# A change to a kernel

A Trainium2 kernel in raw Bass. Each change is traced through the code before it is run; then its result is given, and at the end why.

## The inputs

The reference program's inputs, by name, type and shape:

~~~text
L0_attn_x: float32 [8, 256, 128]
L0_attn_gamma: float32 [128]
L0_attn_beta: float32 [128]
L0_attn_w_qkv: float32 [384, 128]
L0_ffn_wq: float32 [128, 128]
L0_ffn_wk: float32 [32, 128]
L0_ffn_wv: float32 [32, 128]
L0_ffn_wo: float32 [128, 128]
L0_ffn_q_gain: float32 [16]
L0_ffn_k_gain: float32 [4]
L0_ffn_fc_s1: float32 [8, 128, 64]
L0_ffn_fc_s2: float32 [8, 512, 64]
L0_ffn_fc_mix: float32 [8, 512, 128]
L0_ffn_fc_logits: float32 [8]
L0_ffn_pj_s1: float32 [8, 512, 64]
L0_ffn_pj_s2: float32 [8, 128, 64]
L0_ffn_pj_mix: float32 [8, 128, 512]
L0_ffn_pj_logits: float32 [8]
~~~

## The kernel

This version passes the check below. Parts that the changes do not touch are left out, as marked.

~~~python
from contextlib import ExitStack
import concourse.bass as bass
from concourse import mybir
F32 = mybir.dt.float32
BF16 = mybir.dt.bfloat16
U32 = mybir.dt.uint32
ALU = mybir.AluOpType
ACT = mybir.ActivationFunctionType
AX_X = mybir.AxisListType.X
P = 128
BATCH, SEQ, E = 8, 256, 128
HEADS, KV_HEADS, D = 16, 4, 8
GROUPS, QUADS = 4, 4
STRIP = 32
STRIPS = SEQ // STRIP
STREAMS = 4
TURNS = BATCH // STREAMS
TILES = SEQ // P
NHT = TILES * (HEADS + KV_HEADS)
ROWS = 3 * STRIP
MROWS = ROWS + QUADS
HID, BLK, BANK, TOPK = 512, 64, 8, 2
NB_IN = {"fc": E // BLK, "pj": HID // BLK}
# ... lines 24 to 27 left out
for _name, _width in (("ident", P), ("perm", P), ("mask_s", STRIP), ("mask_st", STRIP), ("quad", QUADS),
                      ("ones_bd", STRIP), ("negsel", P), ("cos", TILES * D), ("sin", TILES * D), ("ones", BLK)):
# ... lines 30 to 38 left out
def prob_units():
    units = []
    for a, b in ((0, None), (1, 7), (2, 6), (3, 5)):
        for g in (0, 2):
            unit = [(a, g, 2, 0)]
            if b is not None:
                unit.append((b, g, 2, 2 * (SEQ - STRIP * a)))
            units.append(unit)
    units.append([(4, 0, 4, 0)])
# ... lines 48 to 60 stand in the diff
             + [(5 + t, e, s) for t, e, s in _SPLIT],
    "middle": [(0, "pe", "perm"), (1, "dve", "residual"), (1, "dve", "ln_stats"), (1, "pool", "ln_root"), (2, "dve", "ln_out"),
               (2, "act", "squares"), (3, "dve", "rms_var"), (3, "pool", "rms_root"), (4, "dve", "rms_hat"), (4, "pe", "tr"),
               (5, "act", "xt"), (5, "pe", "proj_tok"), (6, "act", "tok_copy"), (6, "pe", "proj_v"), (7, "act", "vbd"),
               (7, "dve", "head_sums"), (7, "pool", "head_root"), (11, "dve", "head_norm"), (11, "pool", "rope_cos"),
               (12, "dve", "rope_sin"), (12, "pool", "rope_add"), (13, "pe", "tr_qk")]
              + [(14 + t, e, s) for t, e, s in _SPLIT],
    "end": [(0, "pe", "wo"), (1, "dve", "residual"), (1, "act", "squares"), (1, "pool", "sum2"), (2, "dve", "rms_var"),
            (2, "pool", "rms_root"), (3, "dve", "rms_hat"), (3, "pe", "tr"), (4, "act", "xt"), (4, "pe", "fc0"),
            (5, "act", "relu0"), (5, "pool", "square0"), (5, "pe", "fc1"), (6, "act", "relu1"), (6, "pool", "square1"),
            (7, "pe", "pj"), (8, "dve", "last_sum"), (8, "dve", "ln_stats"), (8, "pool", "ln_root"), (9, "dve", "ln_out"),
# ... lines 72 to 78 stand in the diff
    def __init__(self, chains, maxima, products):
        self.maxima, self.products = maxima, products
        steps = [(start + t, n, i, engine, step, (kind, q)) for n, (start, kind, q) in enumerate(chains)
                 for i, (t, engine, step) in enumerate(CHAINS[kind])]
        self.steps = sorted(steps, key=lambda s: s[:3])
        self.ticks = max([self.steps[-1][0] + 1] + [start + NS + 2 for start, _ in maxima])
        self.count, self.use, taken, used = {}, {}, {}, [0, 0]
        for _, _, _, _, step, key in self.steps:
            taken[step] = taken.get(step, 0) + 1
            self.count[step, key] = taken[step]
            if step in FRONT_STEPS:
                bank = sum(used) % 2
                used[bank] += 1
                self.use[step, key] = (bank, used[bank])
# ... lines 93 to 106 stand in the diff
    return STRIP * (s + 1)
def queries_of(s):
    return SEQ - STRIP * s
def build(nc, io, out):
    with ExitStack() as ctx:
# ... lines 112 to 117 left out
        front = psum("front", [P, 2, 512])
        score = psum("score", [P, S_RING, 512])
        score_t = psum("score_t", [P, T_RING, 512])
        pv_bank = psum("pv_bank", [P, 512])
        cst = sb("cst", [P, CONST_COLS])
        def const(name):
            return cst[:, CONSTS[name][0]:CONSTS[name][1]]
# ... lines 125 to 128 left out
        mask_s = sb("mask_s", [P, STRIP], BF16)
        mask_st = sb("mask_st", [P, STRIP], BF16)
# ... lines 131 to 139 left out
        w_fc = sb("w_fc", [P, HID])
        w_pj = sb("w_pj", [P, 4, P])
        minus_half = sb("minus_half", [P, NHT])
        k_bd = [[sb(f"k_bd{q}_{n}", [MROWS, GROUPS * STRIPS, P], BF16) for n in range(2)] for q in range(STREAMS)]
        v_bd = [sb(f"v_bd{q}", [P, STRIPS, GROUPS, STRIP]) for q in range(STREAMS)]
# ... lines 145 to 159 left out
        S = streams()
        parts = sb("parts", [P, 3, 2 * SEQ], BF16)
        qk_res = sb("qk_res", [P, 2 * SEQ])
        k_rows_p1 = sb("k_rows_p1", [ROWS, GROUPS, SEQ], BF16)
# ... lines 164 to 170 left out
        coef = ts("coef", [1, 2, TOPK])
        coef_tmp = ts("coef_tmp", [1, 3, 2])
        coef_b = ts("coef_b", [BLK, 2 * TOPK])
        fc_mix_sb = [ts(f"fc_mix_sb{k}", [P, 4, P]) for k in range(TOPK)]
        fc_s2_sb = [ts(f"fc_s2_sb{k}", [P, 4, BLK]) for k in range(TOPK)]
        fc_s1_sb = [ts(f"fc_s1_sb{k}", [P, BLK]) for k in range(TOPK)]
        pj_mix_sb = [ts(f"pj_mix_sb{k}", [P, HID]) for k in range(TOPK)]
        pj_s2_sb = [ts(f"pj_s2_sb{k}", [P, BLK]) for k in range(TOPK)]
        pj_s1_sb = [ts(f"pj_s1_sb{k}", [P, 4, BLK]) for k in range(TOPK)]
        fc_s1_t = [ts(f"fc_s1_t{k}", [BLK, P]) for k in range(TOPK)]
        pj_s1_t = [ts(f"pj_s1_t{k}", [BLK, HID]) for k in range(TOPK)]
        twice = [ts(f"twice{m}", [BLK, 2, 1024]) for m in range(2)]
        rolled = [ts(f"rolled{m}", [BLK, 1024]) for m in range(4)]
# ... lines 184 to 188 left out
        q_rows, k_rows, q_bd = (S[n] for n in ("q_rows", "k_rows", "q_bd"))
# ... lines 190 to 200 left out
        probs = sb("probs", [P, P_RING, 512])
# ... lines 202 to 204 left out
        top_done, exp_done, coef_done, coefp_done, coefb_done = (sem(n) for n in ("top_done", "exp_done", "coef_done", "coefp_done", "coefb_done"))
        wqkv_tr, wo_ready, w_tr, w_ready, b16_ready, neg_in = (sem(n) for n in ("wqkv_tr", "wo_ready", "w_tr", "w_ready", "b16_ready", "neg_in"))
        s1_tr, s1_ready, mixed, read_a, read_b, folded, fold_read = (sem(n) for n in ("s1_tr", "s1_ready", "mixed", "read_a", "read_b", "folded", "fold_read"))
        roll_in = [sem(f"roll_in{m}") for m in range(2 * TOPK)]
        pool_set, set_chain = sem("pool_set"), sem("set_chain")
        turn_sems = []
        def tsem(name):
            s = sem(name)
            turn_sems.append(s)
# ... lines 214 to 220 stand in the diff
        front_read = [tsem("front0_read"), tsem("front1_read")]
        rows_q0, rows_k0, rows_p1, stored = (tsem(n) for n in ("rows_q0", "rows_k0", "rows_p1", "stored"))
        s_done, s_read, m_ready, m_in = (tsem(n) for n in ("s_done", "s_read", "m_ready", "m_in"))
        t_done, p_ready, pv_done, y_ready = (tsem(n) for n in ("t_done", "p_ready", "pv_done", "y_ready"))
# ... lines 225 to 227 left out
        def source(key):
            return "proj" if key[0] == "front" else "tr_qk"
        members = []
        def sync_setup(sp):
# ... lines 232 to 246 left out
            for w, kind in enumerate(("fc", "pj")):
                for k in range(TOPK):
# ... lines 249 to 256 left out
                        mix, s2, s1 = pj_mix_sb[k][:], pj_s2_sb[k][:], pj_s1_sb[k][:]
                        mix_d = io["pj_mix"].rearrange("a b c -> (a b) c")[bass.ds(idx * E, E)]
                        s2_d = io["pj_s2"].rearrange("a b c -> (a b) c")[bass.ds(idx * E, E)]
                        s1_d = io["pj_s1"].rearrange("a b c -> (a b) c")[bass.ds(idx * HID, HID)].rearrange("(t p) c -> p t c", p=P)
# ... lines 261 to 273 stand in the diff
                nc.gpsimd.memset(v_bd[q][:], 0.0).then_inc(pool_set, 1)
            pool.wait_ge(pool_set, 1 + STREAMS)
        def scalar_setup(act):
            act.wait_ge(coef_done, 1)
            nc.scalar.activation(coef_tmp[:, 1, :], coef_tmp[:, 0, :], ACT.Exp).then_inc(exp_done, 1)
            act.wait_ge(pool_set, 1 + STREAMS)
        def vector_setup(dve):
            n_chain = [0]
            def link(ins):
                n_chain[0] += 1
                ins.then_inc(set_chain, 1)
# ... lines 285 to 295 left out
            link(nc.vector.reciprocal(coef[:, :, 0], coef_tmp[:, 2, :]))
            nc.vector.tensor_tensor(coef[:, :, 1], coef[:, :, 0], coef_tmp[:, 1, :], ALU.mult).then_inc(coef_done, 1)
            dve.wait_ge(cst_in, 16)
            nc.vector.tensor_copy(ident_b[:], const("ident"))
            nc.vector.tensor_copy(mask_s[:], const("mask_s"))
            nc.vector.tensor_copy(mask_st[:], const("mask_st"))
            nc.vector.tensor_copy(negsel[:], const("negsel")).then_inc(b16_ready, 1)
            dve.wait_ge(affine_in, 32)
            dve.wait_ge(wqkv_tr, 1)
            tr = front[:, 0, :].rearrange("p (s n) -> p s n", s=4)
            for w, dst in ((0, wq_t), (1, wk_t)):
                nc.vector.tensor_copy(dst[:].rearrange("p (j c g) -> p j g c", j=4, c=D),
# ... lines 308 to 312 left out
        def vector_fold(dve, step):
            if step == "s1_copy":
                dve.wait_ge(w_tr, 1)
                nc.vector.tensor_copy(wqk_t[:, 0:P], score[:, 0, 0:128])
                nc.vector.tensor_copy(wqk_t[:, P:P + 32], score[:, 0, 128:160])
                for g in range(GROUPS):
                    nc.vector.tensor_copy(wv_t[1][:].rearrange("p (j g c) -> p j g c", j=4, g=4)[:, :, g, :],
# ... lines 320 to 326 stand in the diff
                    ins = nc.vector.tensor_copy(pj_s1_t[k][:], score_t[0:BLK, k, :])
                ins.then_inc(s1_ready, 1)
# ... lines 329 to 335 stand in the diff
                        one = const(name)[:, t * D:(t + 1) * D].rearrange("p (o c) -> p o c", o=1)
                        nc.vector.tensor_copy(full[:, t * P:(t + 1) * P].rearrange("p (h c) -> p h c", c=D),
                                              one.to_broadcast([P, HEADS, D]))
                        nc.vector.tensor_copy(full[:, SEQ + t * 32:SEQ + (t + 1) * 32].rearrange("p (h c) -> p h c", c=D),
                                              one.to_broadcast([P, KV_HEADS, D]))
                dve.wait_ge(gain_done, 32)
                for at, h, src in ((0, HEADS, gain_in[:, 0:HEADS]), (TILES * HEADS, KV_HEADS, gain_in[:, HEADS:])):
                    ins = nc.vector.tensor_copy(gain[:, at:at + TILES * h].rearrange("p (t h) -> p t h", t=TILES),
                                                src.rearrange("p (o h) -> p o h", o=1).to_broadcast([P, TILES, h]))
                ins.then_inc(fold_read, 1)
                dve.wait_ge(fold_read, 2)
            else:
# ... lines 348 to 351 left out
                for rep in range(2):
                    ins = nc.vector.tensor_scalar(twice_at(m, 1, rep), mixed_at(m, 1), coef_b[:, m:m + 1], None, ALU.mult)
                ins.then_inc(read_b, 1)
        def scalar_fold(act, step):
            m = int(step[-1])
            act.wait_ge(coefb_done, 1)
            act.wait_ge(mixed, m + 1)
            if m >= 2:
                act.wait_ge(roll_in[m - 2], 16)
            for rep in range(2):
# ... lines 362 to 367 stand in the diff
            n_in = NB_IN["fc"] if m < 2 else NB_IN["pj"]
            shift = (members[m] % n_in) * (1024 // n_in)
            both = twice[m % 2][:].rearrange("p a n -> p (a n)")
            sp.dma_start(rolled[m][:], both[:, bass.ds(shift, 1024)]).then_inc(roll_in[m], 16)
        def mix_bank(m, half):
            return (score if m % 2 == 0 else score_t)[0:BLK, half, :]
# ... lines 374 to 381 left out
        def tensor_setup(pe):
            pe.wait_ge(cst_in, 16)
            ident = const("ident")
            pe.wait_ge(wqkv_in, 16)
            for s in range(3):
# ... lines 387 to 393 stand in the diff
            pe.transpose(score[:, 0, 128:192], wkv_raw[:], ident[0:64, 0:64])
            pe.wait_ge(wo_ready, 1)
            pe.transpose(score[:, 0, 256:384], wo_perm[:], ident).then_inc(w_tr, 1)
# ... lines 397 to 403 stand in the diff
                    for t in range(4):
                        mm = pe.transpose(score_t[0:BLK, k, t * P:(t + 1) * P], pj_s1_sb[k][:, t, :], ident)
                mm.then_inc(s1_tr, 1)
            elif step == "fold_fc":
                pe.wait_ge(coefb_done, 1)
# ... lines 409 to 415 stand in the diff
                for k in range(TOPK):
                    pe.wait_ge(roll_in[2 + k], 16)
                    for g in range(8):
                        t, h = divmod(g, 2)
                        mm = pe.matmul(pv_bank[BLK * h:BLK * h + BLK, t * P:(t + 1) * P],
                                       pj_s1_t[k][:, BLK * g:BLK * g + BLK], rolled[2 + k][:, g * P:(g + 1) * P],
                                       start=(k == 0 and t == 0), stop=(k == 1), skip_group_check=True)
                mm.then_inc(folded, 1)
            else:
# ... lines 425 to 433 left out
                for half in range(2):
                    rows = slice(BLK * half, BLK * half + BLK)
                    for g in range(NB_IN["fc"] if w == 0 else NB_IN["pj"]):
                        if w == 0:
                            for t in range(4):
                                mm = pe.matmul(mix_bank(m, half)[:, (g * 4 + t) * BLK:(g * 4 + t + 1) * BLK],
                                               fc_mix_sb[k][rows, t, :].rearrange("p (d g) -> p g d", g=2)[:, g, :],
                                               fc_s2_sb[k][rows, t, :], start=True, stop=True)
                        else:
                            mm = pe.matmul(mix_bank(m, half)[:, g * BLK:(g + 1) * BLK],
                                           pj_mix_sb[k][rows, :].rearrange("p (d g) -> p g d", g=8)[:, g, :],
                                           pj_s2_sb[k][rows, :], start=True, stop=True)
                mm.then_inc(mixed, 1)
        def sync_program(sp, plan, x_rows, o_rows):
            for tick in range(plan.ticks):
                for step, key in plan.at(tick, "sp"):
                    kind, q = key
                    n = plan.count[step, key]
                    if kind == "fold":
                        sync_fold(sp, step)
                    elif step == "load":
                        if plan.products and q < 2:
                            sp.wait_ge(y_ready, STREAMS + q + 1)
                        if plan.products:
                            sp.dma_start(x_in[q][:], x_rows[q]).then_inc(loaded[q], 16)
                    elif step == "store":
                        sp.wait_ge(done["ln_out"], plan.count["ln_out", key])
                        sp.dma_start(o_rows[q], x2[q][:]).then_inc(stored, 16)
                    else:
                        name, moves = {
                            "rows_high": ("high", ((q_rows, 0, 0, 0), (q_rows, 0, 1, 0), (k_rows, 0, 0, 0), (k_rows, 0, 2, 0))),
                            "rows_mid": ("mid", ((q_rows, 0, 2, 1), (k_rows, 0, 1, 1))),
                            "rows_low": ("low", ((k_rows, 1, 0, 0), (k_rows, 1, 1, 1), (k_rows, 1, 2, 2),
# ... lines 467 to 473 stand in the diff
                            if rows is q_rows:
                                dst = q_rows[q][:, n_pass]
                            else:
                                dst = k_rows_p1[:] if n_pass else k_rows[q][:]
                            sp.dma_start(dst[32 * block:32 * block + 32], parts[:, part, at:at + SEQ]).then_inc(signal, 16)
                for i, core, u in plan.maxima_at(tick):
                    if u == NS + 1:
                        sp.wait_ge(s_read, (i + 1) * S_USES)
                        for j in range(QUADS):
                            sp.dma_start(q_rows[core % STREAMS][ROWS + j:ROWS + j + 1].rearrange("p a g (s n) -> p (a g s) n", n=STRIP),
                                         mx_t[:, STRIP * j:STRIP * j + STRIP]).then_inc(m_in, 16)
            sp.wait_ge(m_in, 64 * len(plan.maxima))
            if plan.products:
                sp.wait_ge(stored, 16 * STREAMS)
        def pool_program(pool, plan):
            for tick in range(plan.ticks):
                for step, key in plan.at(tick, "pool"):
                    kind, q = key
                    if step == "ln_root":
                        pool.wait_ge(done["ln_stats"], plan.count["ln_stats", key])
                        nc.gpsimd.tensor_tensor(rstd_ln[q][:], var_ln[q][:], minus_half[:, 0:TILES], ALU.pow).then_inc(done[step], 1)
                    elif step == "rms_root":
                        pool.wait_ge(done["rms_var"], plan.count["rms_var", key])
                        nc.gpsimd.tensor_tensor(rstd_rms[q][:], var_rms[q][:], minus_half[:, 0:TILES], ALU.pow).then_inc(done[step], 1)
                    elif step == "head_root":
                        pool.wait_ge(done["head_sums"], plan.count["head_sums", key])
                        nc.gpsimd.tensor_tensor(head_rr[:], head_var[:], minus_half[:], ALU.pow).then_inc(done[step], 1)
                    elif step == "rope_cos":
                        pool.wait_ge(done["head_norm"], plan.count["head_norm", key])
                        nc.gpsimd.tensor_tensor(qk_c[:], qk_n[:], cos_t[:], ALU.mult).then_inc(done[step], 1)
                    elif step == "rope_add":
                        pool.wait_ge(done["rope_cos"], plan.count["rope_cos", key])
                        pool.wait_ge(done["rope_sin"], plan.count["rope_sin", key])
# ... lines 507 to 520 left out
        def scalar_program(act, plan):
            for tick in range(plan.ticks):
                for step, key in plan.at(tick, "act"):
# ... lines 524 to 527 left out
                    elif step == "squares":
                        if kind == "middle":
                            src = y1[q]
                            act.wait_ge(done["ln_out"], plan.count["ln_out", key])
                        else:
                            src = x2[q]
                            bank, use = plan.use["wo", key]
                            act.wait_ge(front_read[bank], use)
                        for t in range(TILES):
                            if TILES * (n - 1) + t:
                                act.wait_ge(done[step], TILES * (n - 1) + t)
                            nc.scalar.activation(junk[:], src[:, t, :], ACT.Square, accum_out=sumsq[q][:, t:t + 1]).then_inc(done[step], 1)
                    elif step == "xt":
                        bank, use = plan.use["tr", key]
                        act.wait_ge(front_full[bank], use)
                        nc.scalar.activation(x_t[q][:], front[:, bank, 0:SEQ], ACT.Copy).then_inc(front_read[bank], 1)
                    elif step == "tok_copy":
                        bank, use = plan.use["proj_tok", key]
                        act.wait_ge(front_full[bank], use)
                        if n > 1:
                            act.wait_ge(done["rope_add"], n - 1)
                        nc.scalar.activation(qk_sq[:], front[:, bank, 0:NHT * D], ACT.Square)
                        nc.scalar.activation(qk_tok[:], front[:, bank, 0:NHT * D], ACT.Copy).then_inc(front_read[bank], 1)
                    elif step == "vbd":
                        bank, use = plan.use["proj_v", key]
                        act.wait_ge(front_full[bank], use)
                        for j in range(QUADS):
                            r = slice(STRIP * j, STRIP * j + STRIP)
                            ins = nc.scalar.activation(v_bd[q][r, :, :, D * j:D * j + D],
                                                       front[r, bank, 0:SEQ].rearrange("p (s g c) -> p s g c", g=4, c=D), ACT.Copy)
                        ins.then_inc(front_read[bank], 1)
                    elif step == "high":
                        bank, use = plan.use[source(key), key]
                        act.wait_ge(front_full[bank], use)
                        if n > 1:
                            act.wait_ge(rows_q0, 48 * (n - 1))
                            act.wait_ge(rows_k0, 48 * (n - 1))
                            act.wait_ge(rows_p1, 96 * (n - 1))
                        nc.scalar.activation(parts[:, 0, :], front[:, bank, :], ACT.Copy).then_inc(done[step], 1)
                    elif step == "mid":
# ... lines 568 to 573 stand in the diff
                        act.wait_ge(front_full[bank], use)
                        if half:
                            act.wait_ge(done["square0"], n)
# ... lines 577 to 584 stand in the diff
                            c, v = divmod(n - P_RING, NP)
                            act.wait_ge(pv_done, c * 5 + v // 2 + 1)
                        nc.scalar.activation(probs[:, n % P_RING, :], score_t[:, n % T_RING, :], ACT.Exp, scale=SCALE).then_inc(p_ready, 1)
        def vector_program(dve, plan):
            n_order = [0]
            def link(ins):
                n_order[0] += 1
                ins.then_inc(dve_order, 1)
                dve.wait_ge(dve_order, n_order[0])
            def step_of(step, key):
# ... lines 595 to 597 left out
                elif step == "ln_stats":
                    if kind == "front":
                        dve.wait_ge(loaded[q], 16)
                        src = x_in[q]
                    else:
                        src = x1[q]
                    for t in range(TILES):
                        ins = nc.vector.bn_stats(bn[q][:, t, :], src[:, t, :])
                    link(ins)
                    for t in range(TILES):
                        ins = nc.vector.bn_aggr(mv[q][:, t, :], bn[q][:, t, :])
                    link(ins)
                    nc.vector.tensor_scalar(var_ln[q][:], mv[q][:, :, 1], LN_EPS, None, ALU.add).then_inc(done[step], 1)
                elif step == "ln_out":
                    src, dst = {"front": (x_in, x_hat), "middle": (x1, y1), "end": (x1, x2)}[kind]
                    dve.wait_ge(done["ln_root"], plan.count["ln_root", key])
                    for t in range(TILES):
                        ins = nc.vector.tensor_scalar(dst[q][:, t, :], src[q][:, t, :], mv[q][:, t, 0:1], rstd_ln[q][:, t:t + 1],
                                                      ALU.subtract, ALU.mult)
                    ins.then_inc(done[step], 1)
                elif step == "rms_var":
                    dve.wait_ge(done["squares"], TILES * plan.count["squares", key])
                    nc.vector.tensor_scalar(var_rms[q][:], sumsq[q][:], 1.0 / E, RMS_EPS, ALU.mult, ALU.add).then_inc(done[step], 1)
                elif step == "rms_hat":
                    dve.wait_ge(done["rms_root"], plan.count["rms_root", key])
# ... lines 623 to 625 left out
                    ins.then_inc(done[step], 1)
                elif step == "xt":
                    bank, use = plan.use["tr", key]
                    dve.wait_ge(front_full[bank], use)
                    nc.vector.tensor_scalar(x_t[q][:], front[:, bank, 0:SEQ], gamma[:, 0:1], beta[:, 0:1], ALU.mult, ALU.add).then_inc(front_read[bank], 1)
                elif step == "residual":
                    bank, use = plan.use["perm" if kind == "middle" else "wo", key]
                    a, dst = (x_in, x1) if kind == "middle" else (y1, x2)
                    dve.wait_ge(front_full[bank], use)
                    nc.vector.tensor_tensor(flat(dst[q]), flat(a[q]), front[:, bank, 0:SEQ], ALU.add).then_inc(front_read[bank], 1)
                    dve.wait_ge(front_read[bank], use)
                elif step == "last_sum":
                    bank, use = plan.use["pj", key]
                    dve.wait_ge(front_full[bank], use)
                    dve.wait_ge(done["sum2"], plan.count["sum2", key])
                    nc.vector.tensor_tensor(flat(x1[q]), flat(x1[q]), front[:, bank, 0:SEQ], ALU.add).then_inc(front_read[bank], 1)
                    dve.wait_ge(front_read[bank], use)
                elif step == "head_sums":
# ... lines 644 to 647 left out
                elif step == "head_norm":
                    dve.wait_ge(done["head_root"], plan.count["head_root", key])
# ... lines 650 to 652 left out
                    dve.wait_ge(done[step], plan.count[step, key])
                elif step == "rope_sin":
                    halves = [t[:].rearrange("p (a h c) -> p a h c", h=2, c=4) for t in (qk_s, qk_n, sin_t)]
                    for h in range(2):
                        ins = nc.vector.tensor_tensor(halves[0][:, :, h, :], halves[1][:, :, 1 - h, :], halves[2][:, :, h, :], ALU.mult)
                    ins.then_inc(done[step], 1)
                elif step == "resid":
                    bank, use = plan.use[source(key), key]
                    dve.wait_ge(done["high"], plan.count["high", key])
                    nc.vector.tensor_tensor(qk_res[:], front[:, bank, :], parts[:, 0, :], ALU.subtract).then_inc(front_read[bank], 1)
                elif step == "low":
# ... lines 664 to 673 stand in the diff
                                                      const("quad")[0:ROWS, j:j + 1], None, ALU.mult)
# ... lines 675 to 681 stand in the diff
                        dve.wait_ge(s_done, use + 1)
                        for strip, g0, ng, off in S_UNITS[u]:
                            w = keys_of(strip)
                            ins = nc.vector.tensor_reduce(mx[:, g0:g0 + ng, strip],
                                                          score[:, use % S_RING, off:off + ng * w].rearrange("p (g k) -> p g k", g=ng),
                                                          AX_X, ALU.max)
                        ins.then_inc(s_read, 1)
# ... lines 689 to 691 left out
                        link(nc.vector.tensor_copy(mx_parts[:, 0, :], all_mx))
                        nc.vector.tensor_tensor(mx_parts[:, 1, :], all_mx, mx_parts[:, 0, :], ALU.subtract).then_inc(m_ready, 1)
                    else:
                        dve.wait_ge(s_done, use + 1)
# ... lines 696 to 706 stand in the diff
                if core < 2:
                    return None
                return ("middle" if STREAMS <= core < CORES else "front", core % STREAMS)
            def scores(i, core, u):
                q, use = core % STREAMS, i * S_USES + u
                if u == 0 and made_by(core):
                    pe.wait_ge(done["bd_k0"], plan.count["bd_k0", made_by(core)])
                if use >= S_RING:
                    pe.wait_ge(s_read, use - S_RING + 1)
                bank = score[:, use % S_RING, :]
                first = True
                for strip, g0, ng, off in S_UNITS[u]:
                    w = keys_of(strip)
                    for g in range(g0, g0 + ng):
                        at = off + (g - g0) * w
                        pe.matmul(bank[:, at:at + w], q_bd[q][:, g * STRIPS + strip, :], k_rows[q][:, g, 0:w],
                                  start=first, stop=False, skip_group_check=True)
                        first = False
                    dst = bank[:, off:off + ng * w].rearrange("p (g k) -> p g k", g=ng)[:, :, w - STRIP:w]
                    mm = pe.matmul(dst, ident_b[:], mask_s[:].rearrange("p (o k) -> p o k", o=1).to_broadcast([P, ng, STRIP]),
                                   start=False, stop=True, skip_group_check=True)
                mm.then_inc(s_done, 1)
            def scores_t(core, u):
                q, n = core % STREAMS, core * NP + u
                if u == 0:
# ... lines 732 to 738 stand in the diff
                first = True
                for strip, g0, ng, off in P_UNITS[u]:
                    w = queries_of(strip)
                    for g in range(g0, g0 + ng):
                        at = off + (g - g0) * w
                        for n_pass in range(2):
                            pe.matmul(bank[:, at:at + w], k_bd[q][n_pass][:, g * STRIPS + strip, :], q_rows[q][:, n_pass, g, STRIP * strip:],
                                      start=first, stop=False, skip_group_check=True)
                            first = False
                    dst = bank[:, off:off + ng * w].rearrange("p (g k) -> p g k", g=ng)[:, :, 0:STRIP]
                    mm = pe.matmul(dst, ident_b[:], mask_st[:].rearrange("p (o k) -> p o k", o=1).to_broadcast([P, ng, STRIP]),
                                   start=False, stop=True, skip_group_check=True)
                mm.then_inc(t_done, 1)
            def product(core, pr):
                q = core % STREAMS
                units = [2 * pr, 2 * pr + 1] if pr < 4 else [8]
                pe.wait_ge(p_ready, core * NP + units[-1] + 1)
                if pr == 0:
                    if core:
                        pe.wait_ge(y_ready, core)
                    if made_by(core):
                        bank, use = plan.use["proj_v", made_by(core)]
                        pe.wait_ge(front_read[bank], use)
                for r in range(len(P_UNITS[units[0]])):
                    for kind in range(2):
                        for g in range(GROUPS):
                            u = units[g // 2] if pr < 4 else 8
                            strip, g0, ng, off = P_UNITS[u][r]
                            w = queries_of(strip)
                            at = off + (g - g0) * w
                            lhs = v_bd[q][:, strip, g, :] if kind == 0 else const("ones_bd")
                            mm = pe.matmul(pv_bank[32 * g:32 * g + 32, kind * SEQ + STRIP * strip:(kind + 1) * SEQ], lhs,
                                           probs[:, (core * NP + u) % P_RING, at:at + w],
                                           start=(strip == 0 and kind == 0), stop=(pr == 4), skip_group_check=True)
                mm.then_inc(pv_done, 1)
            def step_of(step, key):
# ... lines 775 to 779 left out
                elif step == "wo":
                    pe.wait_ge(y_ready, STREAMS + q + 1)
                elif step == "tr":
                    stage = "ln_out" if kind == "front" else "rms_hat"
                    pe.wait_ge(done[stage], plan.count[stage, key])
# ... lines 785 to 787 left out
                elif step == "tr_qk":
                    pe.wait_ge(done["rope_add"], plan.count["rope_add", key])
                elif step == "pj":
                    pe.wait_ge(done["square1"], plan.count["square1", key])
                if use > 1:
                    pe.wait_ge(front_read[bank], use - 1)
                layer = 0 if kind == "front" else 1
                if step in ("perm", "tr", "wo", "pj", "proj_tok"):
                    for t in range(TILES):
                        cols = slice(t * P, (t + 1) * P)
                        if step == "perm":
                            mm = pe.transpose(dst[:, cols], y_t[q][:, cols], const("perm"))
                        elif step == "tr":
                            mm = pe.transpose(dst[:, cols], x_hat[q][:, t, :], ident)
                        elif step == "wo":
                            mm = pe.matmul(dst[:, cols], y_t[q][:, cols], wo_t[:], start=(t == 0), stop=True, skip_group_check=True)
                        elif step == "proj_tok":
                            pe.matmul(dst[:, cols], x_t[q][:, cols], wqk_t[:, 0:P], start=(t == 0), stop=True, skip_group_check=True)
                            mm = pe.matmul(dst[:, SEQ + t * 32:SEQ + (t + 1) * 32], x_t[q][:, cols], wqk_t[:, P:], start=False, stop=True, skip_group_check=True)
                        else:
                            for h in range(4):
                                mm = pe.matmul(dst[:, cols], hid_t[:, h, cols], w_pj[:, h, :], start=(t == 0 and h == 0), stop=(h == 3), skip_group_check=True)
                elif step == "proj":
                    pe.matmul(dst[:, 0:SEQ], wk_t[:], x_t[q][:], start=True, stop=True, skip_group_check=True)
                    mm = pe.matmul(dst[:, SEQ:], wq_t[:], x_t[q][:], start=False, stop=True, skip_group_check=True)
                elif step == "tr_qk":
                    for t in range(2 * TILES):
                        mm = pe.transpose(dst[:, t * P:(t + 1) * P], rot[:, t * P:(t + 1) * P], ident)
                elif step == "proj_v":
                    for s in range(STRIPS):
                        for j in range(QUADS):
                            mm = pe.matmul(dst[32 * j:32 * j + 32, s * 32:s * 32 + 32], x_t[q][:, STRIP * s:STRIP * s + STRIP],
                                           wv_t[layer][:, 32 * j:32 * j + 32], start=True, stop=True, skip_group_check=True)
                else:
                    for i in range(2):
                        h = 2 * int(step[-1]) + i
                        mm = pe.matmul(dst[:, i * SEQ:(i + 1) * SEQ], w_fc[:, h * P:(h + 1) * P], x_t[q][:], start=(i == 0), stop=True, skip_group_check=True)
                mm.then_inc(front_full[bank], 1)
            for tick in range(plan.ticks):
                for i, core, u in plan.maxima_at(tick):
                    if u < NS:
                        scores(i, core, u)
                    elif u == NS + 1:
                        pe.wait_ge(m_ready, i + 1)
# ... lines 832 to 844 stand in the diff
                    else:
                        step_of(step, key)
        def clear_turn():
            with nc.Block() as block:
                @block.gpsimd
                def _(pool):
# ... lines 851 to 854 left out
        def rows_at(ap, at):
            return ap[bass.ds(at, SEQ)].rearrange("(t p) e -> p t e", p=P)
        with nc.Block() as block:
            @block.sync
# ... lines 859 to 865 stand in the diff
                pool_program(pool, PROLOGUE)
            @block.scalar
            def _(act):
# ... lines 869 to 871 left out
            def _(dve):
# ... lines 873 to 875 left out
            def _(pe):
# ... lines 877 to 879 left out
        with nc.Fori(0, TURNS) as turn:
            here = turn * (STREAMS * SEQ)
            after = (turn * (STREAMS * SEQ) + STREAMS * SEQ) % (BATCH * SEQ)
            x_rows = [rows_at(x_flat, (after if q < 2 else here) + q * SEQ) for q in range(STREAMS)]
            o_rows = [rows_at(o_flat, here + q * SEQ) for q in range(STREAMS)]
            with nc.Block() as block:
                @block.sync
                def _(sp):
                    sync_program(sp, LOOP, x_rows, o_rows)
                @block.gpsimd
                def _(pool):
                    pool_program(pool, LOOP)
                @block.scalar
                def _(act):
                    scalar_program(act, LOOP)
                @block.vector
                def _(dve):
                    vector_program(dve, LOOP)
                @block.tensor
                def _(pe):
                    tensor_program(pe, LOOP)
# ... lines 901 to 946 left out
~~~

## The check

Each version is built for the chip and then run in the instruction-level simulator with its race detector on. The run must end, and the outputs must be finite and agree with the reference within bounds. A version can fail by a data race, a semaphore race, a deadlock, NaN or inf, wrong values, a read of memory that it has not written, or a refusal by the build. The simulator fills memory that was never written with NaN and refuses most reads of bytes that still belong to an earlier tile. The race detector takes semaphore waits and drains, with what follows from them, as order. Queue order serves between TensorE's matmuls and transposes, except in the row-tile case below; on another engine it does not order a compute instruction's write after an earlier compute instruction's read, whatever the distance. It also counts as data races, when nothing orders them, two engines on one PSUM bank and 32-partition quadrant, reads included; two matmuls from different row tiles of one tiling mode into one bank and quadrant; and two Pool instructions in which different Q7 cores both read or both write the same 16 partitions, the cores being counted from each operand's start partition. A wait on an engine's compute instruction covers its earlier compute instructions. Most reads of SBUF or PSUM bytes last written under another tensor's name are refused, padding included.

## Change 1, to the kernel above

~~~diff
--- before.py
+++ after.py
@@ -48,13 +48,17 @@
     return units
 S_UNITS, P_UNITS = score_units(), prob_units()
 NS, NP = len(S_UNITS), len(P_UNITS)
-S_RING, T_RING, P_RING = 2, 3, 4
+S_RING, T_RING, P_RING = 3, 2, 4
 BLOCK_TICKS = 14
 CORES = 2 * STREAMS
 T_START = 3
+UNIT_AT = {0: 0, 1: 1, 3: 2, 4: 3, 6: 4, 7: 5, 9: 6, 10: 7, 12: 8}
+PRODUCT_AT = {2: 0, 5: 1, 8: 2, 11: 3, 13: 4}
+T_TICKS = 14
 S_USES = NS + 1
 _SPLIT = [(0, "act", "high"), (1, "dve", "resid"), (1, "sp", "rows_high"), (2, "act", "mid"), (3, "sp", "rows_mid"),
-          (3, "dve", "low"), (4, "sp", "rows_low"), (7, "dve", "bd_q"), (8, "dve", "bd_k0"), (9, "dve", "bd_k1")]
+          (3, "dve", "low"), (4, "sp", "rows_low"), (7, "dve", "bd_q"), (8, "dve", "bd_k0"),
+          (9, "act", "bd_k1a"), (10, "act", "bd_k1b")]
 CHAINS = {
     "front": [(0, "sp", "load"), (2, "dve", "ln_stats"), (2, "pool", "ln_root"), (3, "dve", "ln_out"), (3, "pe", "tr"),
               (4, "dve", "xt"), (4, "pe", "proj"), (5, "pe", "proj_v"), (6, "act", "vbd")]
@@ -72,7 +76,7 @@
             (10, "sp", "store")],
     "fold": [(0, "pe", "s1_tr"), (1, "dve", "s1_copy")]
             + [(m + t, e, f"{s}{m}") for m in range(2 * TOPK) for t, e, s in ((1, "pe", "mix"), (2, "act", "copy_a"), (2, "dve", "copy_b"), (3, "sp", "roll"))]
-            + [(7, "pe", "fold_fc"), (9, "pe", "fold_pj"), (10, "dve", "fold_copy")],
+            + [(7, "pe", "fold_fc"), (8, "sp", "negatives"), (9, "pe", "fold_pj"), (10, "dve", "fold_copy"), (10, "pe", "fold_end")],
 }
 FRONT_STEPS = ("perm", "tr", "proj", "proj_v", "proj_tok", "tr_qk", "wo", "fc0", "fc1", "pj")
 class Schedule:
@@ -93,14 +97,15 @@
     def maxima_at(self, tick):
         return [(i, core, tick - start) for i, (start, core) in enumerate(self.maxima) if 0 <= tick - start <= NS + 1]
     def products_at(self, tick):
-        return [(i, core, tick - start) for i, (start, core) in enumerate(self.products) if 0 <= tick - start <= NP]
+        return [(i, core, UNIT_AT.get(tick - start), PRODUCT_AT.get(tick - start))
+                for i, (start, core) in enumerate(self.products) if 0 <= tick - start < T_TICKS]
     def at(self, tick, engine):
         return [(step, key) for t, _, _, e, step, key in self.steps if t == tick and e == engine]
 PROLOGUE = Schedule([(0, "front", 0), (6, "front", 1), (8, "fold", 0)], [(18, CORES)], [])
-LOOP = Schedule([(0, "front", 2), (BLOCK_TICKS - 2, "front", 3)]
-                + [((q + 1) * BLOCK_TICKS, "middle", q) for q in range(STREAMS)]
-                + [((q + 5) * BLOCK_TICKS, "end", q) for q in range(STREAMS)]
-                + [(5 * BLOCK_TICKS + 10, "front", 0), (6 * BLOCK_TICKS + 10, "front", 1)],
+LOOP = Schedule([(0, "front", 2), (BLOCK_TICKS, "front", 3)]
+                + [((q + 1) * BLOCK_TICKS + T_START, "middle", q) for q in range(STREAMS)]
+                + [((q + 5) * BLOCK_TICKS + T_START, "end", q) for q in range(STREAMS)]
+                + [(5 * BLOCK_TICKS + 11, "front", 0), (6 * BLOCK_TICKS + 10, "front", 1)],
                 [(n * BLOCK_TICKS, n + 1) for n in range(CORES)],
                 [(n * BLOCK_TICKS + (T_START if n else 0), n) for n in range(CORES)])
 def keys_of(s):
@@ -214,7 +219,7 @@
             return s
         done = {n: tsem(n + "_done") for n in (
             "ln_stats", "ln_root", "ln_out", "squares", "rms_var", "rms_root", "rms_hat", "high", "mid", "low",
-            "vbd", "bd_q", "bd_k0", "bd_k1", "head_sums", "head_root", "head_norm", "rope_cos", "rope_sin", "rope_add",
+            "vbd", "bd_q", "bd_k0", "bd_k1a", "bd_k1b", "head_sums", "head_root", "head_norm", "rope_cos", "rope_sin", "rope_add",
             "sum2", "square0", "square1")}
         loaded = [tsem(f"loaded{q}") for q in range(STREAMS)]
         front_full = [tsem("front0_full"), tsem("front1_full")]
@@ -261,13 +266,12 @@
                     sp.dma_start(mix, mix_d).then_inc(bank_in, 16)
                     sp.dma_start(s2, s2_d).then_inc(bank_in, 16)
                     sp.dma_start(s1, s1_d).then_inc(bank_in, 16)
-        def sync_setup_end(sp):
+        def sync_negatives(sp):
             sp.wait_ge(b16_ready, 1)
             for q in range(STREAMS):
                 for n in range(2):
                     src = negsel[ROWS:MROWS, :].rearrange("p (o n) -> p o n", o=1).to_broadcast([QUADS, GROUPS * STRIPS, P])
                     sp.dma_start(k_bd[q][n][ROWS:MROWS, :, :], src).then_inc(neg_in, 16)
-            sp.wait_ge(neg_in, 16 * 2 * STREAMS)
         def pool_setup(pool):
             nc.gpsimd.memset(minus_half[:], -0.5).then_inc(pool_set, 1)
             for q in range(STREAMS):
@@ -320,7 +324,7 @@
                                           score[:, 0, 160:192].rearrange("p (j c) -> p j c", j=4))
                 nc.vector.tensor_copy(wo_t[:], score[:, 0, 256:384]).then_inc(w_ready, 1)
                 dve.wait_ge(coefp_done, 1)
-                nc.vector.tensor_copy(coef_b[:], score_t[0:BLK, 2, 0:4]).then_inc(coefb_done, 1)
+                nc.vector.tensor_copy(coef_b[:], score[0:BLK, 2, 0:4]).then_inc(coefb_done, 1)
                 dve.wait_ge(s1_tr, 1)
                 for k in range(TOPK):
                     nc.vector.tensor_copy(fc_s1_t[k][:], pv_bank[0:BLK, k * P:(k + 1) * P])
@@ -329,7 +333,7 @@
                 dve.wait_ge(coefb_done, 1)
             elif step == "fold_copy":
                 dve.wait_ge(folded, 2)
-                nc.vector.tensor_copy(w_fc[:], score_t[:, 2, :])
+                nc.vector.tensor_copy(w_fc[:], score[:, 2, :])
                 nc.vector.tensor_copy(w_pj[:].rearrange("p t n -> p (t n)"), pv_bank[:]).then_inc(fold_read, 1)
                 for name, full in (("cos", cos_t), ("sin", sin_t)):
                     for t in range(TILES):
@@ -362,6 +366,8 @@
                 ins = nc.scalar.activation(twice_at(m, 0, rep), mixed_at(m, 0), ACT.Copy, scale=coef_b[:, m:m + 1])
             ins.then_inc(read_a, 1)
         def sync_fold(sp, step):
+            if step == "negatives":
+                return sync_negatives(sp)
             m = int(step[-1])
             sp.wait_ge(read_a, m + 1)
             sp.wait_ge(read_b, m + 1)
@@ -387,7 +393,7 @@
                 mm = pe.transpose(front[:, 0, s * P:(s + 1) * P], w_raw[:, s, :], ident)
             mm.then_inc(wqkv_tr, 1)
             pe.wait_ge(coef_done, 2)
-            pe.matmul(score_t[0:BLK, 2, 0:4], const("ones")[0:1, :], coef[:].rearrange("p a b -> p (a b)"),
+            pe.matmul(score[0:BLK, 2, 0:4], const("ones")[0:1, :], coef[:].rearrange("p a b -> p (a b)"),
                       start=True, stop=True).then_inc(coefp_done, 1)
             pe.wait_ge(w_in, 64)
             pe.transpose(score[:, 0, 0:128], w_raw[:, 3, :], ident)
@@ -397,7 +403,9 @@
             pe.wait_ge(w_ready, 1)
         def tensor_fold(pe, step):
             ident = const("ident")
-            if step == "s1_tr":
+            if step == "fold_end":
+                pe.wait_ge(fold_read, 1)
+            elif step == "s1_tr":
                 pe.wait_ge(bank_in, 16 * 12)
                 for k in range(TOPK):
                     pe.transpose(pv_bank[0:BLK, k * P:(k + 1) * P], fc_s1_sb[k][:], ident)
@@ -409,7 +417,7 @@
                 for k in range(TOPK):
                     pe.wait_ge(roll_in[k], 16)
                     for g in range(2):
-                        mm = pe.matmul(score_t[BLK * g:BLK * g + BLK, 2, :], fc_s1_t[k][:, BLK * g:BLK * g + BLK],
+                        mm = pe.matmul(score[BLK * g:BLK * g + BLK, 2, :], fc_s1_t[k][:, BLK * g:BLK * g + BLK],
                                        rolled[k][:, g * 512:(g + 1) * 512], start=(k == 0), stop=(k == 1), skip_group_check=True)
                 mm.then_inc(folded, 1)
             elif step == "fold_pj":
@@ -467,7 +475,7 @@
                                                  (q_rows, 1, 0, 2), (q_rows, 1, 1, 1), (q_rows, 1, 2, 0)))}[step]
                         sp.wait_ge(done[name], plan.count[name, key])
                         if step == "rows_low" and n > 1:
-                            sp.wait_ge(done["bd_k1"], n - 1)
+                            sp.wait_ge(done["bd_k1b"], n - 1)
                         for rows, n_pass, block, part in moves:
                             signal = rows_p1 if n_pass else (rows_q0 if rows is q_rows else rows_k0)
                             at = SEQ if rows is q_rows else 0
@@ -568,6 +576,14 @@
                         bank, use = plan.use[source(key), key]
                         act.wait_ge(front_read[bank], use)
                         nc.scalar.activation(parts[:, 1, :], qk_res[:], ACT.Copy).then_inc(done[step], 1)
+                    elif step in ("bd_k1a", "bd_k1b"):
+                        act.wait_ge(rows_p1, 96 * n)
+                        first = 2 if step == "bd_k1b" else 0
+                        for j in range(first, first + 2):
+                            ins = nc.scalar.activation(k_bd[q][1][0:ROWS, :, STRIP * j:STRIP * j + STRIP],
+                                                       k_rows_p1[:].rearrange("p g (s n) -> p (g s) n", n=STRIP),
+                                                       ACT.Copy, scale=const("quad")[0:ROWS, j:j + 1])
+                        ins.then_inc(done[step], 1)
                     else:
                         half = int(step[-1])
                         bank, use = plan.use[f"fc{half}", key]
@@ -577,8 +593,8 @@
                         elif n > 1:
                             act.wait_ge(done["square1"], n - 1)
                         nc.scalar.activation(relu[:], front[:, bank, :], ACT.Relu).then_inc(front_read[bank], 1)
-                for i, core, u in plan.products_at(tick):
-                    if u < NP:
+                for i, core, u, _ in plan.products_at(tick):
+                    if u is not None:
                         n = i * NP + u
                         act.wait_ge(t_done, n + 1)
                         if n >= P_RING:
@@ -664,10 +680,8 @@
                     dve.wait_ge(done["mid"], plan.count["mid", key])
                     nc.vector.tensor_tensor(parts[:, 2, :], qk_res[:], parts[:, 1, :], ALU.subtract).then_inc(done[step], 1)
                 else:
-                    signal, dmas, src, dst = {"bd_q": (rows_q0, 3, q_rows[q][0:ROWS, 0], q_bd[q]),
-                                              "bd_k0": (rows_k0, 3, k_rows[q][:], k_bd[q][0]),
-                                              "bd_k1": (rows_p1, 6, k_rows_p1[:], k_bd[q][1])}[step]
-                    dve.wait_ge(signal, 16 * dmas * plan.count[step, key])
+                    signal, src, dst = {"bd_q": (rows_q0, q_rows[q][0:ROWS, 0], q_bd[q]), "bd_k0": (rows_k0, k_rows[q][:], k_bd[q][0])}[step]
+                    dve.wait_ge(signal, 48 * plan.count[step, key])
                     for j in range(QUADS):
                         ins = nc.vector.tensor_scalar(dst[0:ROWS, :, STRIP * j:STRIP * j + STRIP],
                                                       src.rearrange("p g (s n) -> p (g s) n", n=STRIP),
@@ -675,7 +689,8 @@
                     ins.then_inc(done[step], 1)
             for tick in range(plan.ticks):
                 for step, key in plan.at(tick, "dve"):
-                    step_of(step, key)
+                    if step not in ("bd_q", "bd_k0"):
+                        step_of(step, key)
                 for i, core, u in plan.maxima_at(tick):
                     use = i * S_USES + min(u, NS)
                     if u < NS:
@@ -696,11 +711,14 @@
                         if i:
                             dve.wait_ge(m_in, 64 * i)
                         nc.vector.tensor_copy(mx_t[:], score[0:64, use % S_RING, 0:64].bitcast(BF16)).then_inc(s_read, 1)
-                for i, core, u in plan.products_at(tick):
-                    if u == NP:
+                for i, core, _, pr in plan.products_at(tick):
+                    if pr == 4:
                         dve.wait_ge(pv_done, (i + 1) * 5)
                         link(nc.vector.reciprocal(rden[:], pv_bank[:, SEQ:]))
                         nc.vector.tensor_tensor(y_t[core % STREAMS][:], pv_bank[:, 0:SEQ], rden[:], ALU.mult).then_inc(y_ready, 1)
+                for step, key in plan.at(tick, "dve"):
+                    if step in ("bd_q", "bd_k0"):
+                        step_of(step, key)
         def tensor_program(pe, plan):
             ident = const("ident")
             def made_by(core):
@@ -732,7 +750,7 @@
                     if core:
                         pe.wait_ge(m_in, 64 * core)
                     if made_by(core):
-                        pe.wait_ge(done["bd_k1"], plan.count["bd_k1", made_by(core)])
+                        pe.wait_ge(done["bd_k1b"], plan.count["bd_k1b", made_by(core)])
                 if n >= T_RING:
                     pe.wait_ge(p_ready, n - T_RING + 1)
                 bank = score_t[:, n % T_RING, :]
@@ -832,13 +850,11 @@
                         use = i * S_USES + NS
                         pe.wait_ge(s_read, use - S_RING + 1)
                         pe.transpose(score[0:64, use % S_RING, 0:64].bitcast(BF16), mx_parts[:].rearrange("p t n -> p (t n)"), ident_b[:]).then_inc(s_done, 1)
-                for _, core, u in plan.products_at(tick):
-                    if u < NP:
+                for _, core, u, pr in plan.products_at(tick):
+                    if u is not None:
                         scores_t(core, u)
-                    if u >= 2 and u % 2 == 0:
-                        product(core, u // 2 - 1)
-                    if u == NP:
-                        product(core, 4)
+                    if pr is not None:
+                        product(core, pr)
                 for step, key in plan.at(tick, "pe"):
                     if key[0] == "fold":
                         tensor_fold(pe, step)
@@ -859,7 +875,7 @@
             def _(sp):
                 sync_setup(sp)
                 sync_program(sp, PROLOGUE, None, None)
-                sync_setup_end(sp)
+                sp.wait_ge(neg_in, 16 * 2 * STREAMS)
             @block.gpsimd
             def _(pool):
                 pool_setup(pool)
~~~

### Trace

1. Hunks in order.
- Rings: `S_RING` 2→3, `T_RING` 3→2; `score` is [P,3,512], `score_t` [P,2,512]. New tables `UNIT_AT`, `PRODUCT_AT`. DVE step `bd_k1` becomes ACT steps `bd_k1a`, `bd_k1b` at offsets 9 and 10.
- Fold chain: new `negatives` (sp, 8) and `fold_end` (pe, 10).
- `products_at` spans 14 ticks. LOOP starts: front 3 at 14, middles 17/31/45/59, ends 73/87/101/115, front 0 at 81, front 1 at 94.
- Semaphores `bd_k1a`, `bd_k1b`.
- `sync_negatives`: DMAs into `k_bd[q][n][96:100]`, wait on `neg_in` moved to the end of the prologue.
- `coef` matmul, `coef_b` copy, `fold_fc`, `w_fc` copy: `score_t` slot 2 → `score` slot 2.
- `rows_low` and `scores_t` wait on `bd_k1b`.
- ACT writes `k_bd[q][1][0:96]`.
- DVE `bd_q`, `bd_k0` move to the end of their tick.
- PE units and products follow the tables.

2. PSUM total: 2 + 3 + 2 + 1 = 8 banks, as before. The fold uses `score_t` slots 0 and 1 only (`k`, `half`), inside the new size.

3. `score` slot 2 in setup and fold. The `coef` matmul writes it, `coefp_done` gates the copy, `fold_fc` waits `coefb_done`, `fold_copy` waits `folded` 2. `mix_bank` uses slots 0 and 1, so no overlap. New user: prologue maxima from tick 18. Use 2 comes at tick 20 and writes slot 2, with no ring wait since `use >= S_RING` is false. The `w_fc` read is at tick 18. Is the write ordered after it? `fold_end` at tick 18 does `pe.wait_ge(fold_read, 1)`, and the first increment sits on the `w_pj` copy after the `w_fc` copy. Closed. No cycle: `fold_copy` needs only `fold_pj` (tick 17). Uses 0 and 1 overwrite slots 0 and 1, last read for m=2; `fold_pj` waited `roll_in[2]`, which follows `read_a`, `read_b` at 3.

4. `negatives` at tick 16. It waits `b16_ready`, set in `vector_setup`. The DMAs write partitions 96:100; the ACT and DVE writes touch partitions 0:96. The first reader, `scores_t`, is in the LOOP, after `sp.wait_ge(neg_in, 128)` ends the prologue block. Disjoint and ordered.

5. ACT `bd_k1a/b`. Operands: SBUF in and out, 96 partitions from 0, scale a [96,1] fp32 pointer; `scalar_fold` already has `ACT.Copy, scale=coef_b[...]`, and the Trainium skill, ScalarE: Activation LUTs, allows per-partition scale pointers. `n` comes from lines left out; the `high` branch uses it as the step count. `rows_p1` gets 6×16 = 96 per chain, so `96 * n` is the full count. Next increments need `bd_k1b` n, which follows the wait. The two halves write columns 0:64 and 64:128. `rows_low` waiting on `bd_k1b` covers `bd_k1a` as an earlier ACT instruction.

6. Does the `k_bd[q][1]` write follow the previous reader? Middle q at 17+14q writes at +23, +24; core q's `scores_t` read it long before, and the chain starts with `perm`, which reads `y_t[q]`. Its wait is in lines left out. Front 0 at 81 writes at 95, 96; core 4 units run from 59 to 71, and `load` waits `y_ready` 5. Front 1 waits `y_ready` 6. Covered through load, proj, low, `rows_low`.

7. Rings. Units at offsets 0,1,3,4,6,7,9,10,12; products at 2,5,8,11,13. PE unit n waits `p_ready` n−1: unit 2 needs the exp of unit 0, done at offset 0. ACT exp n waits `pv_done` c·5+v//2+1: n=4 needs product 0 (offset 2), n=8 needs product 2 (offset 8), n=9 (v=5) needs 3, n=12 (v=8) needs 5 at the previous core's offset 13, while unit 3 is at offset 4. All earlier. Core 7 starts at 101 and ends at 114; end 3 at 115 keeps `ticks` beyond that.

8. Producer ticks against consumers. Core i≥1 products start at 14i+3, last product and `y_t` at 14i+16. Middle q `perm` at 14q+17 follows (core 0 finishes at 13). End q `wo` at 73+14q; core 4+q finishes at 72+14q. Front 0 `load` at 81 needs core 4 (72); front 1 at 94 needs core 5 (86). `m_in` 64·core: maxima for core c start at 14(c−1) and finish at +NS+1; NS is left out, and the starts are unchanged.

9. `bd_k0` against `scores` u=0. Front 2: `bd_k0` at 13, core 2 maxima at 14. Front 3: 27, maxima at 28. Middle 0: 17+22 = 39, core 4 maxima at 42. Front 0: 81+13 = 94, core 8 maxima at 98. `bd_k1b`: front 2 at 15 against 31; front 3 at 29 against 45; middle q at 41+14q against 59+14q. No PE wait precedes its producer. At tick 13 DVE now does `y_t` before `bd_k0`; product 4 needs only unit 8's exp at 12.

10. Shared split buffers across chains. Split starts: 5, 19, 31, 45, 59, 73, then front 0 at 86, middle none, front 1 at 99. Gaps 14, 12, 14, 14, 14, 13, 13. `rows_low` n at start+4 waits `bd_k1b` n−1 at previous start+10; with gap 12, 35 against 29. ACT `high` n waits `rows_p1` 96(n−1), issued at previous +4. Prologue: splits at 5 and 11. `bd_k1b` 1 at 15, `rows_low` 2 at 15, on SP. ACT at tick 15 before it: front 0's step sorts first by chain index. ACT `high` 2 at 11 needs `rows_low` 1 at 9; `mid` 2 at 13 needs `resid` at 12; fold copies at 10 to 13 wait `roll_in[m-2]`, issued at 11 and 12. SP is blocked only until ACT reaches 15. `bd_k1a` 2 at 20 follows.

11. Semaphore exactness on `rows_q0`, `rows_k0`. Prologue: `bd_q` 1 at 12 waits 48; chain 2's `rows_high` is at SP tick 12 and waits `high` 2, which waits `rows_q0` 48. Could chain 2's increments be unordered with DVE's wait? `high` 2 is issued only after the value reached 48 from chain 1's three DMAs, so only those meet 48. Prologue ticks 12 and 13 are unchanged; deferring within the tick puts `resid` 2 ahead of `bd_q` 1, and `resid` needs only `high` 2. Destinations differ by q. For `rows_p1`, the same holds via `bd_k1b`.

12. `front` banks. Assignment alternates in sorted order. A PE step waits for the reader of two front steps back. Middle 0 `tr_qk` 30, middle 1 `perm` 31; `resid` 32 reads the first bank; next PE front step `tr` 35. Front 3 `proj` 18, `perm` 17, `proj_v` 19 needs `residual` 18; `tr` 21 needs `resid` 20. Tick 17 has `tr` then `perm`; `proj` 18 reuses `tr`'s bank and needs DVE `xt` at 18, which waits only on `tr`. Front 0: `tr` 84, `proj` 85, `proj_v` 86, `wo` 87 needs `resid` 87 on DVE, sorted after... end 1's `residual` at 88, so no cycle. Front 1: `tr` 97, `proj` 98, `proj_v` 99, `wo` 101. End 1 `pj` 94, read at 95. End 0 `fc0` 77, `fc1` 78, `pj` 80; middle 3 `tr_qk` 72, `wo` 73, `resid` 74, `tr` 76. Each reader comes first.

13. Stream buffers: front 0 at 81 shares `mv`, `bn`, `rstd_ln` with end 0, whose `ln_out` is at 82; front `ln_stats` at 83 rewrites `bn`, and `mv` after `link`, which covers the earlier DVE read. Front 1 `ln_stats` falls at 96, the tick of end 1 `ln_out`; end sorts first. `x_hat`, `x_t` reuse follows `ln_root` and `front` waits.

14. Weighing. No certain fault appears. The riskiest new access is the prologue `scores` write into `score` slot 2, closed by `pe.wait_ge(fold_read, 1)`. Residual risk lies in races through waits in omitted lines under the shifted schedule. The forecast is a pass.

Verdict before the run: it passes the check (chance of passing: 66 in 100).

### Result

The version passed the check.

## Why change 1 passed

A near version failed with a data race:

~~~text
PsumBankConflict: PSUM bank conflict (core 0): DVE READ(score) and the earlier PE WRITE(score) both use PSUM bank 4, partitions 0-31, and nothing orders them: the earlier instruction is PE instruction #182 and engine DVE is only synchronized with PE instructions through #173.
Prior Instruction I-697 :  PE Matmult out=[dt.float32@score_set+1216:[[1536, 128], [224, 2], [1, 32]]] in=[dt.bfloat16@mask_s_set:[[32, 128], [0, 2], [1, 32]], dt.bfloat16@ident_b_set:[[128, 128], [1, 128]]] start_tensor_calc=False stop_tensor_calc=True tile_size=(128, 128) tile_position=(0, 0)  update:S[s_done]++1
[cut]
~~~

From that version to this one:

~~~diff
--- before.py
+++ after.py
@@ -77,5 +77,5 @@
     "fold": [(0, "pe", "s1_tr"), (1, "dve", "s1_copy")]
             + [(m + t, e, f"{s}{m}") for m in range(2 * TOPK) for t, e, s in ((1, "pe", "mix"), (2, "act", "copy_a"), (2, "dve", "copy_b"), (3, "sp", "roll"))]
-            + [(7, "pe", "fold_fc"), (8, "sp", "negatives"), (9, "pe", "fold_pj"), (10, "dve", "fold_copy")],
+            + [(7, "pe", "fold_fc"), (8, "sp", "negatives"), (9, "pe", "fold_pj"), (10, "dve", "fold_copy"), (10, "pe", "fold_end")],
 }
 FRONT_STEPS = ("perm", "tr", "proj", "proj_v", "proj_tok", "tr_qk", "wo", "fc0", "fc1", "pj")
@@ -404,5 +404,7 @@
         def tensor_fold(pe, step):
             ident = const("ident")
-            if step == "s1_tr":
+            if step == "fold_end":
+                pe.wait_ge(fold_read, 1)
+            elif step == "s1_tr":
                 pe.wait_ge(bank_in, 16 * 12)
                 for k in range(TOPK):
~~~

The change moves the folded `w_fc` from `score_t` slot 2 to `score` slot 2. In the passing kernel the read stood in `score_t`, which `PROLOGUE` never writes after the fold, since its products list is empty. Slot 2 of `score` now belongs to the score ring. The prologue maxima start at tick 18 and use 2 writes that slot at tick 20. The only ring wait, `if use >= S_RING`, is false for use 2.

The new `fold_end` step closes this. `pe.wait_ge(fold_read, 1)` at tick 18 is met by the `w_pj` copy, and by the check's rule a wait on an engine's compute instruction covers its earlier compute instructions, so it covers `tensor_copy(w_fc[:], score[:, 2, :])`.

The near version lacked that step. Its message names I-697, a `mask_s` matmul at `score_set+1216`, which is 1024 + 192: slot 2, width 224, bank 4 after the two `front` banks. The line naming the DVE read is cut. Of the printed DVE reads of slot 2, the `coef_b` copy is ordered by `coefb_done` and the ring's own reads, the `tensor_reduce`s and the `mx_t` copy, wait on `s_done`, which leaves the `w_fc` copy, ordered with PE only through `folded`.

The message says that nothing orders the two on bank 4, partitions 0-31, and the deciding rule is in the Trainium skill, PSUM — Partial Sum Buffer: two engines on one bank and quadrant need an order between them, else a collision error and wrong data can follow. No chip run was made (not run).

The trace in hindsight. The forecast was right. Step 3 decided it: it found the unguarded use 2 on `score` slot 2 and closed it with `pe.wait_ge(fold_read, 1)`, the wait that the near version lacked.

Step 1 says the `neg_in` wait "moved to the end of the prologue". It already ran there, in `sync_setup_end`; the DMAs moved, to tick 16.

Step 3 says `fold_copy` "needs only `fold_pj`". `folded` 2 also counts `fold_fc` (tick 15), and `gain_done` 32 is awaited after the first increment. No cycle results.

Steps 5, 6 and 8 rested on left-out lines: `n`, the `perm` wait and `NS`. The pass settles those doubts, and step 14's residual races, for the simulator only.

To carry over. When a PSUM slot used during setup moves into a ring, or a ring grows over it, check the ring's first trips, which skip the ring wait. Where nothing else orders it, the first write to that slot needs a semaphore wait that covers the last setup read of that bank by another engine.
